# A change to a kernel

A Trainium2 kernel in raw Bass. Each change is traced through the code before it is run; then its result is given, and at the end why.

## The inputs

The reference program's inputs, by name, type and shape:

~~~text
x: float32 [2, 256, 512]
ctx_4096: float32 [2, 512, 512]
L0_attn_Wq: float32 [512, 512]
L0_attn_Wk: float32 [512, 128]
L0_attn_Wv: float32 [512, 128]
L0_attn_Wo: float32 [512, 512]
L0_xattn_Wq: float32 [512, 512]
L0_xattn_bq: float32 [512]
L0_xattn_Wk: float32 [512, 512]
L0_xattn_bk: float32 [512]
L0_ffn_w_gate: float32 [1376, 512]
L0_ffn_w_up: float32 [1376, 512]
L0_ffn_w_down: float32 [512, 1376]
~~~

## The kernel

This version passes the check below. Parts that the changes do not touch are left out, as marked.

~~~python
from contextlib import ExitStack
import numpy as np
import concourse.bass as bass
from concourse import mybir
F32 = mybir.dt.float32
F32R = mybir.dt.float32r
F16 = mybir.dt.float16
BF16 = mybir.dt.bfloat16
ALU = mybir.AluOpType
ACT = mybir.ActivationFunctionType
AX = mybir.AxisListType
P = 128
B, T, D = 2, 256, 512
TT = B * T // P
KD = D // P
HEADS, KV, DH = 32, 8, 16
GROUP = HEADS // KV
NG = B * KV
# ... lines 19 to 21 left out
IT = 11
LAST = INNER - (IT - 1) * P
QK = (HEADS + KV) * DH
# ... lines 25 to 30 stand in the diff
def inner_rows(it):
    return P if it < IT - 1 else LAST
def decoder_layer(nc, x_d, ctx_d, ctxT_d, wqkv_d, wo_d, xwq_d, xwk_d, bq_d, bk_d,
                  gate_d, up_d, down_d, ident_d, mask_d, rope_d, out_d):
    stack = ExitStack()
    with stack:
        def sb(name, shape, dt=F32, where=stack):
            return where.enter_context(nc.sbuf_tensor(name, shape, dt))
        def sb_twice(name, shape, where=stack):
            first = ExitStack()
# ... lines 41 to 43 left out
        def sem(name):
            return stack.enter_context(nc.semaphore(name))
# ... lines 46 to 48 left out
        roped_lo = sb("roped_lo", [P, 2, 2, B * T], F32R, places)
# ... lines 50 to 59 left out
        roped_hi = sb("roped_hi", [P, 2, 2, B * T], F32R, places)
# ... lines 61 to 64 left out
        wo, wo_r = sb_twice("wo", [P, KD, D])
# ... lines 66 to 72 left out
        xnT_hi = sb("xnT_hi", [P, KD, B * T], F32R, places)
        xnT_lo = sb("xnT_lo", [P, KD, B * T], F32R, places)
        tab = sb("tab", [P, 2, T], F32, places)
        places.close()
# ... lines 77 to 85 stand in the diff
        places.close()
        ctx_cols = sb("ctx_cols", [P, KD, T])
        crow = sb("crow", [P, KD, 32])
# ... lines 89 to 102 left out
        mx = sb("mx", [P, 2, 2, 2, 2])
        mT = sb("mT", [2 * GROUP, 2, P], F32R)
# ... lines 105 to 130 left out
        early = ExitStack()
        qs = sb("qs", [P, B, HEADS // 2, T], F32R, early)
        ks = sb("ks", [P, B, KV, T], F32R, early)
# ... lines 134 to 137 left out
        turned = sb("turned", [P, 2, 2, B * T], F32, before_prob)
        turned_sin = sb("turned_sin", [P, 2, B * T], F32, before_prob)
        before_prob.close()
        late = ExitStack()
        ctxT, ctx_n = [None] * B, [None] * B
        ctxT[0] = sb("ctxT0", [P, KD, CTX], F32, late)
        ctx_n[0] = sb("ctx_n0", [P, PT, D], F32, late)
        ctxT[1], ctxT1_r = sb_twice("ctxT1", [P, KD, CTX], late)
# ... lines 146 to 169 left out
        ps = stack.enter_context(nc.psum_tensor("ps", [P, 8, D], F32))
        x_in = [sem(f"x_in{t}") for t in range(TT)]
        ident_in = sem("ident_in")
        wqkv_in = [sem(f"wqkv_in{k}") for k in range(KD)]
        const_in, xw_in, wo_in, raw_in = (
            sem("const_in"), sem("xw_in"), sem("wo_in"), sem("raw_in"))
        ones_placed, k_low_copied = sem("ones_placed"), sem("k_low_copied")
        k_placed, q_placed = [sem(f"k_placed{b}") for b in range(B)], [
            [sem(f"q_placed{b}{t}") for t in range(2)] for b in range(B)]
        ctxT_in, ctx_in = [sem(f"ctxT_in{b}") for b in range(B)], [sem(f"ctx_in{b}") for b in range(B)]
        m_placed = [sem("m_placed0"), sem("m_placed1")]
        out_stored = sem("out_stored")
        consts_set, bkbc_set, k_zeroed = sem("consts_set"), sem("bkbc_set"), sem("k_zeroed")
        bkq_set = sem("bkq_set")
        up_in = [sem(f"up_in{k}") for k in range(KD)]
# ... lines 185 to 191 stand in the diff
        qkv_ps, rope_read, roped_ready = sem("qkv_ps"), sem("rope_read"), sem("roped_ready")
        hi_ready, lo_ready = sem("hi_ready"), sem("lo_ready")
        vT_sb, v_ps, v_sb = sem("vT_sb"), sem("v_ps"), sem("v_sb")
        side_full = [sem(f"side_full{s}") for s in range(4)]
        side_read = [sem(f"side_read{s}") for s in range(4)]
        column_ps, column_read = sem("column_ps"), sem("column_read")
        split_hi, split_lo, evacuated_hi = sem("split_hi"), sem("split_lo"), sem("evacuated_hi")
        smax_ps, max_done, mT_ps, m_sb = sem("smax_ps"), sem("max_done"), sem("mT_ps"), sem("m_sb")
        sT_ps, exp_done, causal_done = sem("sT_ps"), sem("exp_done"), sem("causal_done")
        pv_ps, pv_sb, oT_ps, norm_done = sem("pv_ps"), sem("pv_sb"), sem("oT_ps"), sem("norm_done")
        abs_done, inv_ready, pool_whole, dve_whole, tern_ready = (
            sem("abs_done"), sem("inv_ready"), sem("pool_whole"), sem("dve_whole"), sem("tern_ready"))
        tot_ready, dve_step = sem("tot_ready"), sem("dve_step")
        xnb_ready, hT_hi = sem("xnb_ready"), sem("hT_hi")
        gate_ps, up_ps, gate_sb, inter_ready, in_hi_ready, in_lo_ready = (
            sem("gate_ps"), sem("up_ps"), sem("gate_sb"), sem("inter_ready"),
            sem("in_hi_ready"), sem("in_lo_ready"))
        down_ps, out_ready = sem("down_ps"), sem("out_ready")
# ... lines 210 to 215 stand in the diff
                return [halves[:, :, 0:64].rearrange("p t (d g) -> p t d g", g=KV), halves[:, :, 64:P]]
            return [w[:, at:at + P].rearrange("p (z e m) -> p z e m", z=2, m=8)
                    for at in (2 * P * kind, 2 * P * kind + P)]
# ... lines 219 to 224 left out
        def slots(g):
            first = 8 * (g % 2) + 2 * (g // 2)
            return slice(first, first + 2)
        def low_weights(k):
            return wqkv_lo0[:, :] if k == 0 else wqkv_lo1[:, :] if k == 1 else wqkv_lo2[:, k - 2, :]
        def group(i):
            b, j = divmod(i, KV)
            return b, 2 * (j % 4) + j // 4
# ... lines 233 to 243 left out
        def wait_whole(eng, w, c):
            if (w, c) in POOL_CHUNKS:
                eng.wait_ge(pool_whole, POOL_CHUNKS.index((w, c)) + 1)
            else:
                eng.wait_ge(dve_whole, DVE_CHUNKS.index((w, c)) + 1)
# ... lines 249 to 251 left out
            return t if layer == 0 else TT + 4 * (t // 2) + 2 * (layer - 1) + t % 2
        BEFORE = [("a", 0, 0), ("a", 0, 1)]
# ... lines 254 to 261 stand in the diff
            ([], [], [("a", 2, 1), ("abs", 1, 0)]),
            ([], [], [("a1", 3, 0), ("abs", 1, 1)]),
# ... lines 264 to 274 stand in the diff
            ([("xT", 2, 1)], [("cc", 2)],
# ... lines 276 to 283 stand in the diff
                 ("xs", 2), ("low", "ctx", 1), ("low", "ctx", 2), ("xs", 3), ("low", "ctx", 3), ("xpT", 2),
# ... lines 285 to 291 stand in the diff
            bank_of = 2 if piece == ("sum", 2) else 0
            return ps[:, bank_of, T:T + 1]
        def column_no(piece):
            return [COLUMN_AT[n] for n in COLUMNS].index(piece) + 1
        def beside(it, slot):
            return BESIDE[it][slot]
        in_bank = ("u", "a", "c", "cc", "wo", "xT", "g", "xs", "xpT", "xo")
        SIDE_BANKS = (6, 7, 1, 0)
        side_at, used = {}, [0] * len(SIDE_BANKS)
        def take_banks(pieces, turns):
            for n, piece in enumerate([p for p in pieces if p[0] in in_bank]):
# ... lines 303 to 309 stand in the diff
                                                    for p in beside(it, slot)], (2, 3, 0))
        take_banks(AFTER, (1, 0))
        def side_bank(*piece):
            return ps[:, SIDE_BANKS[side_at[piece][0]], :]
# ... lines 314 to 316 left out
        def wait_side_read(eng, *piece):
            s, n = side_at[piece]
            eng.wait_ge(side_read[s], n + 1)
# ... lines 320 to 330 left out
        def whole(eng, unit, w, c):
# ... lines 332 to 334 left out
            rows, at, n = chunks(w)[c]
# ... lines 336 to 340 left out
        def _(sp):
# ... lines 342 to 348 left out
            for k in range(KD):
                sp.dma_start(wqkv[:, k, :], wqkv_d[k * P:(k + 1) * P, :]).then_inc(wqkv_in[k], 16)
            sp.dma_start(xwq[:, :, :], xwq_d.rearrange("(k p) n -> p k n", p=P)).then_inc(xw_in, 16)
            sp.dma_start(xwk[:, :, :], xwk_d.rearrange("(k p) n -> p k n", p=P)).then_inc(xw_in, 16)
            raw_k = raw[:, 0:KD * INNER].rearrange("p (k n) -> p k n", k=KD)
            sp.dma_start(raw_k, gate_d.rearrange("(k p) n -> p k n", p=P)).then_inc(raw_in, 16)
            sp.wait_ge(consts_set, 2)
            sp.wait_ge(k_zeroed, 2)
# ... lines 357 to 359 left out
            def scatter_k(b):
                for high, copies in ((True, (0, 2)), (False, (1,))):
                    sp.wait_ge(hi_ready if high else lo_ready, 2 * b + 2 if high else b + 1)
                    if not high:
                        sp.wait_ge(k_low_copied, b + 1)
                    for c in copies:
                        for o in range(2):
                            src = (roped_hi if high else roped_lo)[:, 0, o, b * T:(b + 1) * T]
                            sp.dma_start(ks[2 * c + o:P:8, b, :, :].bitcast(F32), src.bitcast(F32)
                                         ).then_inc(k_placed[b], 16)
            def scatter_q(pair, b, o):
# ... lines 371 to 377 stand in the diff
                                     ).then_inc(q_placed[b][pair - 1], 16)
            scatter_k(0)
# ... lines 380 to 388 left out
            def place_maxima(i):
                b, g = group(i)
                sp.wait_ge(m_sb, i + 1)
                for z in range(2):
                    sp.dma_start(qs[64 * z + 6:64 * z + 7, b, slots(g), :].bitcast(F32),
                                 mT[GROUP * z:GROUP * z + GROUP, i % 2, :].bitcast(F32)
                                 ).then_inc(m_placed[i % 2], 16)
# ... lines 396 to 430 left out
        def _(pool):
# ... lines 432 to 439 left out
            nc.gpsimd.memset(qs[:, 1, :, :].rearrange("p s q -> p (s q)").bitcast(F32), 0.0).then_inc(q_zeroed[1], 1)
            root(0)
            root(1)
            pool.wait_ge(const_in, 16 * 4)
            for c in range(2):
                for z in range(2):
                    nc.gpsimd.tensor_copy(angles[:, c, :, z, :, :], rope[:, :, c, 8 * c:8 * c + 8].unsqueeze(
                        3).broadcast_to([P, 2, 8, 8])).then_inc(angles_set, 1)
            root(2)
            root(3)
            for n in range(3 * KD):
                kind, k = divmod(n, KD)
                pool.wait_ge(w_high, n + 1)
                for to, w, high in zip(packed(kind, low_weights(k)), loaded(kind, wqkv[:, k, :]), packed(kind, wqkv_hi[:, k, :])):
                    ins = nc.gpsimd.tensor_tensor(to, w, high.bitcast(F32), ALU.subtract)
# ... lines 455 to 462 stand in the diff
            pool.wait_ge(w_low, 3 * KD)
            nc.gpsimd.tensor_scalar(bkq, xwq[:, 0, :], bqk[:, 1, 0:1], None, ALU.mult).then_inc(bkq_set, 1)
            for k in range(1, KD):
                nc.gpsimd.tensor_scalar(bkq_term, xwq[:, k, :], bqk[:, 1, k:k + 1], None, ALU.mult
                                        ).then_inc(bkq_set, 1)
                pool.wait_ge(bkq_set, 2 * k)
                nc.gpsimd.tensor_tensor(bkq, bkq, bkq_term, ALU.add).then_inc(bkq_set, 1)
# ... lines 470 to 476 left out
            for it in range(NG + 4):
                i = it - 2
                if 0 <= i < NG:
                    pool.wait_ge(exp_done, i + 1)
                    for first in (0, 4 * T):
# ... lines 482 to 484 left out
                        nc.gpsimd.affine_select(out=v, in_=v, compare_op=ALU.is_ge, fill=0.0, base=0,
                                                pattern=[[0, GROUP], [1, P]],
                                                channel_multiplier=-1).then_inc(causal_done, 1)
                side(beside(it, 0) + beside(it, 1) + beside(it, 2))
            side(AFTER)
# ... lines 490 to 496 stand in the diff
                act.wait_ge(xnT_ps, t + 1)
                nc.scalar.copy(xnT_hi[:, :, t * P:(t + 1) * P],
                               bank(t).rearrange("p (k q) -> p k q", k=KD)).then_inc(xnT_high, 1)
# ... lines 500 to 505 left out
            def high_keys(b):
                cols = slice(b * T, (b + 1) * T)
                act.wait_ge(roped_ready, 2 * b + 2)
                for to in (slice(0, 64), slice(64, P)):
                    nc.scalar.copy(roped_hi[to, 0, :, cols], turned[0:64, 0, :, cols]).then_inc(hi_ready, 1)
            def copy_low_keys(b):
                cols = slice(b * T, (b + 1) * T)
                act.wait_ge(lo_ready, b + 1)
                nc.scalar.copy(roped_lo[64:P, 0, :, cols], roped_lo[0:64, 0, :, cols].bitcast(F32)
                               ).then_inc(k_low_copied, 1)
            def values(b):
# ... lines 517 to 528 stand in the diff
                    act.wait_ge(up_in[c], 16)
                elif c == 0:
                    act.wait_ge(raw_in, 16 * [1, 0, 2 + KD][w])
                if w == 0 and c > 0:
                    act.wait_ge(abs_done, c)
                to = up_q[:, KD - 1, :] if w == 0 else tern_target(w)[0:rows, at:at + n]
                nc.scalar.activation(to, raw[0:rows, at:at + n], ACT.Abs,
                                     accum_out=part[0:rows, w, c:c + 1]).then_inc(abs_done, 1)
            def ternary(w, c):
                rows, at, n = chunks(w)[c]
# ... lines 539 to 541 left out
                nc.scalar.activation(tern_target(w)[0:rows, at:at + n], raw[0:rows, at:at + n], ACT.Sign,
                                     bias=neground[0:rows, :]).then_inc(tern_ready, 1)
            def xattn_prob(t):
# ... lines 545 to 547 left out
                nc.scalar.activation(xprob[:, t % 2, :], side_bank("xs", t), ACT.Exp, bias=xnb[:, t:t + 1],
                                     scale=D ** -0.5, accum_out=xsum[:, t:t + 1]).then_inc(side_done("xs", t), 1)
# ... lines 550 to 635 left out
            nc.scalar.mul(qs[:, 0, :, :].rearrange("p s q -> p (s q)"),
                          ones[:, 0:1].broadcast_to([P, HEADS // 2 * T]), 0.0).then_inc(q_zeroed[0], 1)
# ... lines 638 to 644 left out
            nc.scalar.copy(tab[:, :, :], bank(6).rearrange("p (c q) -> p c q", c=2)).then_inc(tab_sb, 1)
# ... lines 646 to 656 left out
            high_weights(2, 3)
            act.wait_ge(v_ps, 1)
# ... lines 659 to 672 stand in the diff
                i = it - 2
                if 0 <= i < NG:
# ... lines 675 to 681 left out
                if 0 <= i < NG:
# ... lines 683 to 685 left out
                    nc.scalar.copy(oT[:, i % 2, :], bank(7, T)).then_inc(pv_sb, 1)
# ... lines 687 to 689 left out
        def _(dve):
# ... lines 691 to 711 left out
            def low_tile(t):
                dve.wait_ge(xnT_high, t + 1)
                cols = slice(t * P, (t + 1) * P)
                nc.vector.tensor_tensor(xnT_lo[:, :, cols], bank(t).rearrange("p (k q) -> p k q", k=KD),
                                        xnT_hi[:, :, cols].bitcast(F32), ALU.subtract).then_inc(xnT_low, 1)
            def turn(src, to, to_sin, rows, blocks):
                for c, out in ((0, to), (1, to_sin)):
                    nc.vector.tensor_tensor(out, src, tab[0:rows, c, :].unsqueeze(1).broadcast_to([rows, blocks, T]),
                                            ALU.mult).then_inc(rope_read, 1)
            def rotate_keys(b):
                dve.wait_ge(qkv_ps, b + 1)
                dve.wait_ge(tab_sb, 1)
                cols = slice(b * T, (b + 1) * T)
                cos, sin = turned[0:64, 0, :, cols], turned_sin[0:64, :, cols]
                turn(ps[0:64, 4 + b, :].rearrange("p (o q) -> p o q", o=2), cos, sin, 64, 2)
                dve.wait_ge(rope_read, 2 * b + 2)
                nc.vector.tensor_tensor(cos[:, 0, :], cos[:, 0, :], sin[:, 1, :], ALU.subtract
                                        ).then_inc(roped_ready, 1)
                nc.vector.tensor_tensor(cos[:, 1, :], cos[:, 1, :], sin[:, 0, :], ALU.add).then_inc(roped_ready, 1)
            def low_keys(b):
                cols = slice(b * T, (b + 1) * T)
# ... lines 733 to 760 stand in the diff
            link(nc.vector.memset(part[:, :, :], 0.0))
            def start(t):
# ... lines 763 to 776 left out
            low_tile(3)
            rotate_keys(0)
# ... lines 779 to 792 stand in the diff
                                        ALU.mult).then_inc(column_read, 1)
                dve.wait_ge(column_read, column_no(("sum", w)))
                link(nc.vector.tensor_scalar(tot[:, w:w + 1], scl[:, w:w + 1], EPS, None, ALU.add))
                nc.vector.reciprocal(inv[:, w:w + 1], tot[:, w:w + 1]).then_inc(inv_ready, 1)
            def sum_parts(w):
                dve.wait_ge(abs_done, CH[w + 1])
                nc.vector.tensor_reduce(tot[:, w:w + 1], part[:, w, :], AX.X, ALU.add).then_inc(tot_ready, 1)
            def add_self(t):
                wait_side(dve, "wo", t)
                nc.vector.tensor_tensor(x[:, t, :], x[:, t, :], side_bank("wo", t), ALU.add
                                        ).then_inc(side_done("wo", t), 1)
                wait_side_read(dve, "wo", t)
                stats(norm_no(1, t))
            def before(layer, t):
                n = norm_no(layer, t) - 2
                if n >= TT:
                    wait_side(dve, "xT", 1 + (n - TT) % 4 // 2, tile_of(n))
                else:
# ... lines 811 to 816 stand in the diff
                if t >= 2:
                    wait_side(dve, "xpT", t - 2)
                link(nc.vector.tensor_tensor_reduce(xprob[:, t % 2, :], xn[:, norm_no(1, t) % 2, :], ubc[:, :], 1.0,
                                                    0.0, ALU.mult, ALU.add, xr[:, t:t + 1]))
                link(nc.vector.tensor_tensor(xr[:, t:t + 1], xr[:, t:t + 1], cvec[:, KD:KD + 1], ALU.add))
            def x_bias(t):
                c = slice(t, t + 1)
                wait_side(dve, "xs", t)
                link(nc.vector.tensor_reduce(xmx[:, c], side_bank("xs", t), AX.X, ALU.max))
                link(nc.vector.tensor_tensor(xmx[:, c], xmx[:, c], xr[:, c], ALU.add))
                link(nc.vector.tensor_tensor(xnb[:, c], xr[:, c], xmx[:, c], ALU.subtract))
                nc.vector.tensor_scalar(xnb[:, c], xnb[:, c], D ** -0.5, None, ALU.mult).then_inc(xnb_ready, 1)
            def add_cross(t):
                wait_side_read(dve, "xs", t)
# ... lines 831 to 843 left out
            def ffn(n):
# ... lines 845 to 864 left out
            def low_parts(piece):
# ... lines 866 to 874 left out
                elif kind == "cc":
                    cols = slice(arg[0] % 2 * P, (arg[0] % 2 + 1) * P)
# ... lines 877 to 884 left out
            def take_column(piece):
                dve.wait_ge(column_ps, column_no(piece))
                if piece[0] == "dot":
                    nc.vector.tensor_copy(cvec[:, KD:KD + 1], column(piece)).then_inc(column_read, 1)
                    return
                scale_of(piece[1])
                if piece[1] == 2:
                    link(nc.vector.tensor_tensor(out_scale[:, 0:1], scl[:, 0:1], scl[:, 1:2], ALU.mult))
                    link(nc.vector.tensor_scalar(out_scale[:, 1:2], out_scale[:, 0:1], scl[:, 2:3],
                                                 1.0 / INTER_SCALE, ALU.mult, ALU.mult))
            def side(pieces):
                for piece in pieces:
                    kind, arg = piece[0], piece[1:]
                    if kind == "low":
                        name, k = arg
                        dve.wait_ge(split_hi, SPLITS.index(arg) + 1)
# ... lines 901 to 906 left out
                    elif kind == "c":
                        wait_side(dve, *piece)
                        row = crow[:, :, :]
                        nc.vector.tensor_tensor(row, side_bank(*piece)[:, 0:KD * 32].rearrange("p (k r) -> p k r", k=KD),
                                                fold[:, :].unsqueeze(1).broadcast_to([P, KD, 32]),
                                                ALU.mult).then_inc(side_done(*piece), 1)
                        wait_side_read(dve, *piece)
                        nc.vector.tensor_reduce(cvec[:, 0:KD], row, AX.X, ALU.add).then_inc(c_ready, 1)
                    elif kind == "part":
                        sum_parts(*arg)
                    elif kind == "whole":
                        whole(dve, nc.vector, *arg)
                    elif kind == "wo":
# ... lines 920 to 925 stand in the diff
                        add_cross(*arg)
                    elif kind == "n3":
                        normalise(norm_no(2, arg[0]), lambda: before(2, arg[0]))
                    elif kind == "hl":
# ... lines 930 to 937 stand in the diff
                    dve.wait_ge(oT_ps, i + 1)
                    o = ps[:, 7, T:2 * T].rearrange("p (q h e) -> p q h e", q=2, h=GROUP)
                    link(nc.vector.reciprocal(rden[:, i % 2, :, :], o[:, :, :, DH]))
                    for q in range(2):
                        nc.vector.tensor_tensor(
                            ctx_tok[b][:, q, 4 * DH * g:4 * DH * (g + 1)].rearrange("p (h d) -> p h d", d=DH),
# ... lines 944 to 972 stand in the diff
            side(AFTER)
        @block.tensor
        def _(pe):
# ... lines 976 to 979 left out
            def tile_T(t):
                pe.wait_ge(xn_ready, t + 1)
                transpose_tile(bank(t), xn[:, t % 2, :]).then_inc(xnT_ps, 1)
# ... lines 983 to 990 left out
            def keys_high(b):
                cols = slice(b * T, (b + 1) * T)
# ... lines 993 to 1001 left out
            def keys_low(b):
                cols = slice(b * T, (b + 1) * T)
# ... lines 1004 to 1010 left out
            def project(pair):
# ... lines 1012 to 1016 left out
                for o in range(2):
                    out = bank(PAIR_BANK[pair] + o)
                    cols = slice((2 * pair + o) * P, (2 * pair + o + 1) * P)
# ... lines 1020 to 1043 left out
            def wait_side_free(*piece):
                s, n = side_at[piece]
                if n >= 1:
                    pe.wait_ge(side_read[s], n)
            def side_products(pieces):
                for piece in pieces:
                    kind, arg = piece[0], piece[1:]
                    if piece in side_at:
                        s = side_at[piece][0]
                        to = side_bank(*piece)
# ... lines 1054 to 1059 stand in the diff
                    if kind in ("a", "a1"):
                        m, half = arg
                        halved = ("a1", m, half) in HALVED
                        for k in range(KD // 2 if halved and kind == "a" else 0, KD // 2 if kind == "a1" else KD):
# ... lines 1064 to 1081 left out
                    elif kind == "wo":
# ... lines 1083 to 1085 left out
                        cols = slice(t % 2 * P, (t % 2 + 1) * P)
# ... lines 1087 to 1111 left out
                    elif kind == "xs":
# ... lines 1113 to 1117 left out
                        cols = slice(t % 2 * P, (t % 2 + 1) * P)
# ... lines 1119 to 1149 left out
            def ffn_up(n):
                b, it = divmod(n, IT)
                r = inner_rows(it)
                cols = slice(it * P, it * P + r)
# ... lines 1154 to 1204 left out
            keys_low(0)
            keys_high(1)
            keys_low(1)
# ... lines 1208 to 1219 stand in the diff
                if i % KV == 0:
                    pe.wait_ge(k_placed[b], 16 * 6)
# ... lines 1222 to 1260 stand in the diff
                if piece[0] == "dot":
                    pe.wait_ge(dot_ready, 1)
                    terms = dotp[:, :]
                else:
# ... lines 1265 to 1271 stand in the diff
                pe.wait_ge(m_placed[i % 2], 32 * (i // 2 + 1))
# ... lines 1273 to 1279 stand in the diff
                                     start=True, stop=True)
                def late(z):
                    return nc.tensor.matmul(ps[:, 5, z * T:(z + 1) * T], ks[rows[z], b, g, P:T],
                                            qs[rows[z], b, slots(g), P:T], start=True, stop=True)
                early(0)
                late(1).then_inc(second_rows, 1)
                early(1)
                pe.wait_ge(second_rows, i + 1)
                late(0).then_inc(sT_ps, 1)
# ... lines 1289 to 1296 stand in the diff
                for h in range(GROUP):
                    j = h % 2 * 2 + h // 2
                    nc.tensor.matmul(ps[32 * h:32 * h + 32, 7, 0:T], vaug[:, 2 * b, g, :],
# ... lines 1300 to 1307 left out
            def output_T(i):
                pe.wait_ge(pv_sb, i + 1)
                for q in range(2):
# ... lines 1311 to 1323 stand in the diff
                side_products(beside(it, 1))
# ... lines 1325 to 1333 stand in the diff
def kernel(**inputs):
    import concourse.bacc as _bacc
    from concourse.bass_utils import run_bass_kernel_spmd as _run
    a = {k: np.asarray(v) for k, v in inputs.items()}
    order = [(2 * n + par) * GROUP + h for n in range(KV // 2) for h in range(GROUP) for par in range(2)]
# ... lines 1339 to 1341 left out
    cos, sin = np.cos(angle), np.sin(angle)
    table = np.stack([np.concatenate([cos, cos], 1), np.concatenate([-sin, sin], 1)], 1)
    rope = np.ascontiguousarray(table.reshape(2, P, 2, DH).transpose(1, 0, 2, 3).astype(np.float32))
    mask = np.where(np.arange(P)[None, :] > np.arange(P)[:, None], np.float32(MASKED), np.float32(0)).astype(np.float32)
# ... lines 1346 to 1361 left out
~~~

## The check

Each version is built for the chip and then run in the instruction-level simulator with its race detector on. The run must end, and the outputs must be finite and agree with the reference within bounds. A version can fail by a data race, a semaphore race, a deadlock, NaN or inf, wrong values, a read of memory that it has not written, or a refusal by the build. The simulator fills memory that was never written with NaN and refuses most reads of bytes that still belong to an earlier tile.

## Change 1, to the kernel above

~~~diff
--- before.py
+++ after.py
@@ -25,6 +25,8 @@
 QKV = QK + KV * DH
 WARM_UP = 4
 MASKED = -1.0e30
+LOWEST = -3.0e38
+MAXIMA = 8
 EPS = 1e-5
 ROUND = 1.5 * 2.0 ** 23
 INTER_SCALE = 1.0 / 16
@@ -77,9 +79,7 @@
         gate_q = sb("gate_q", [P, KD, INNER], BF16)
         up_q = sb("up_q", [P, KD, INNER], BF16)
         ident = sb("ident", [P, P])
-        identb = sb("identb", [P, P], BF16)
-        maskb = sb("maskb", [P, P], BF16)
-        maskf = sb("maskf", [P, P])
+        maskf = sb("maskf", [P, 2 * P])
         rope = sb("rope", [P, 2, 2, DH])
         places = ExitStack()
         wqkv_lo0 = sb("wqkv_lo0", [P, QKV], F32R, places)
@@ -185,7 +185,7 @@
         q_zeroed = [sem("q_zeroed0"), sem("q_zeroed1")]
         dot_ready, c_ready, neground_set = sem("dot_ready"), sem("c_ready"), sem("neground_set")
         var_ready, rstd_ready, xn_ready = sem("var_ready"), sem("rstd_ready"), sem("xn_ready")
-        first_rows, second_rows = sem("first_rows"), sem("second_rows")
+        first_rows, second_rows, half_ps = sem("first_rows"), sem("second_rows"), sem("half_ps")
         xnT_ps, xnT_high, xnT_low = sem("xnT_ps"), sem("xnT_high"), sem("xnT_low")
         angles_set = sem("angles_set")
         tab_ps, tab_sb, w_high, w_low = sem("tab_ps"), sem("tab_sb"), sem("w_high"), sem("w_low")
@@ -210,6 +210,7 @@
         def bank(n, width=D):
             return ps[:, n, 0:width]
         PAIR_BANK = (4, 6, 4)
+        QUERIES = [(1, 0), (2, 0), (1, 1), (2, 1)]
         def packed(kind, w):
             if kind == 0:
                 halves = w[:, 0:2 * P].rearrange("p (t c) -> p t c", t=2)
@@ -254,8 +255,8 @@
         BESIDE = [
             ([], [], [("a1", 1, 0)]),
             ([("part", 0)], [], [("a", 1, 0)]),
-            ([("whole", 0, 0), ("whole", 0, 1)], [], [("tern", 0, 0), ("u",), ("whole", 0, 2), ("whole", 0, 3)]),
-            ([], [], [("a1", 1, 1), ("tern", 0, 1)]),
+            ([("whole", 0, 0), ("whole", 0, 1)], [], [("tern", 0, 0), ("u",), ("whole", 0, 2)]),
+            ([("whole", 0, 3)], [], [("a1", 1, 1), ("tern", 0, 1)]),
             ([], [], [("a", 1, 1), ("tern", 0, 2)]),
             ([], [], [("a", 2, 0), ("tern", 0, 3)]),
             ([], [], [("a1", 2, 1)]),
@@ -264,11 +265,10 @@
             ([], [], [("a", 3, 0), ("abs", 1, 2)]),
             ([], [("c",)], [("a", 3, 1), ("abs", 1, 3)]),
             ([("cc", 0), ("part", 1)], [("cc", 1)], [("wo", 0)]),
-            ([("whole", 1, 0), ("whole", 1, 1)], [],
-             [("tern", 1, 0), ("wo", 1), ("n2", 0), ("whole", 1, 2), ("whole", 1, 3)]),
-            ([("xT", 1, 0)], [("n2", 1)], [("xT", 1, 1), ("tern", 1, 1), ("high", "wo", 0)]),
-            ([("g", 0, 0)], [], [("tern", 1, 2), ("g", 0, 1), ("low", "wo", 0), ("high", "wo", 1)]),
-            ([("xs", 0)], [], [("xs", 1), ("tern", 1, 3), ("low", "wo", 1), ("high", "wo", 2)]),
+            ([("whole", 1, 0), ("whole", 1, 1)], [], [("tern", 1, 0), ("wo", 1)]),
+            ([("n2", 0)], [("xT", 1, 0)], [("n2", 1), ("xT", 1, 1), ("whole", 1, 2), ("tern", 1, 1), ("high", "wo", 0)]),
+            ([("g", 0, 0), ("whole", 1, 3)], [("r2", 0)], [("tern", 1, 2), ("g", 0, 1), ("r2", 1), ("high", "wo", 1)]),
+            ([("xs", 0)], [("low", "wo", 0)], [("xs", 1), ("tern", 1, 3), ("low", "wo", 1), ("high", "wo", 2)]),
             ([("low", "wo", 2)], [("xpT", 0)], [("xo", 0), ("xpT", 1), ("abs", 2, 0), ("abs", 2, 1)]),
             ([("high", "wo", 3), ("n3", 0)], [("xo", 1), ("low", "wo", 3)], [("abs", 2, 2)]),
             ([("xT", 2, 0)], [("n3", 1)], [("hl", 0), ("abs", 2, 3), ("abs", 2, 4), ("part", 2)]),
@@ -276,8 +276,8 @@
              [("hl", 1), ("cc", 3), ("whole", 2, 0), ("tern", 2, 0), ("whole", 2, 1), ("whole", 2, 2), ("tern", 2, 1),
               ("whole", 2, 3), ("whole", 2, 4), ("tern", 2, 2)]),
         ]
-        AFTER = [("wo", 2), ("tern", 2, 3), ("tern", 2, 4), ("ffn", 0), ("n2", 2), ("wo", 3), ("ffn", 1),
-                 ("xT", 1, 2), ("n2", 3), ("ffn", 2), ("high", "ctxT", 0), ("xT", 1, 3), ("high", "ctxT", 1),
+        AFTER = [("wo", 2), ("tern", 2, 3), ("tern", 2, 4), ("ffn", 0), ("n2", 2), ("r2", 2), ("wo", 3), ("ffn", 1),
+                 ("xT", 1, 2), ("n2", 3), ("r2", 3), ("ffn", 2), ("high", "ctxT", 0), ("xT", 1, 3), ("high", "ctxT", 1),
                  ("low", "ctxT", 0), ("ffn", 3), ("low", "ctxT", 1), ("high", "ctxT", 2), ("high", "ctxT", 3),
                  ("g", 1, 0), ("low", "ctxT", 2), ("low", "ctxT", 3), ("high", "ctx", 0), ("high", "ctx", 1),
                  ("g", 1, 1), ("low", "ctx", 0), ("ffn", 4), ("high", "ctx", 2), ("high", "ctx", 3),
@@ -285,7 +285,7 @@
                  ("ffn", 5), ("xpT", 3), ("xo", 2), ("ffn", 6),
                  ("n3", 2), ("xo", 3), ("xT", 2, 2), ("hl", 2), ("ffn", 7), ("ffn", 8), ("n3", 3), ("ffn", 9),
                  ("xT", 2, 3), ("hl", 3)] + [("ffn", n) for n in range(10, 2 * IT + 2)]
-        COLUMN_AT = {1: ("sum", 0), 6: ("dot",), 11: ("sum", 1), 18: ("sum", 2)}
+        COLUMN_AT = {1: ("sum", 0), 6: ("dot",), 10: ("sum", 1), 18: ("sum", 2)}
         UP_LOADS, CTX_LOAD, DOWN_LOADS = {3: (0, 1), 5: (2, 3)}, 9, {13: (0, 1), 15: (2, 3)}
         COLUMNS = sorted(COLUMN_AT)
         def column(piece):
@@ -303,7 +303,7 @@
                 s = turns[n % len(turns)]
                 side_at[piece] = (s, used[s])
                 used[s] += 1
-        take_banks(BEFORE, (0, 1))
+        take_banks(BEFORE, (2, 3))
         used_before = list(used)
         take_banks([p for it in range(NG) for slot in range(3) for p in beside(it, slot)] + beside(NG, 0), (0,))
         take_banks(beside(NG, 1) + beside(NG, 2) + [p for it in range(NG + 1, NG + 4) for slot in range(3)
@@ -371,7 +371,8 @@
                 if o == 0 and pair == 1:
                     sp.wait_ge(q_zeroed[b], 1)
                 for high, copies in ((True, (0, 1)), (False, (2,))):
-                    sp.wait_ge(hi_ready if high else lo_ready, 2 * pair + o + (3 if high else 1))
+                    n = QUERIES.index((pair, b))
+                    sp.wait_ge(hi_ready if high else lo_ready, (4 if high else 2) + n + 1)
                     src = (roped_hi if high else roped_lo)[:, pair % 2, o, b * T:(b + 1) * T]
                     for c in copies:
                         sp.dma_start(qs[2 * c + o:P:8, b, 8 * (pair - 1):8 * pair, :].bitcast(F32), src.bitcast(F32)
@@ -455,8 +456,7 @@
                 ins.then_inc(w_low, 1)
             pool.wait_ge(const_in, 16 * 4)
             pool.wait_ge(ident_in, 16)
-            nc.gpsimd.tensor_copy(identb[:, :], ident[:, :]).then_inc(bkbc_set, 1)
-            nc.gpsimd.tensor_copy(maskb[:, :], maskf[:, :]).then_inc(bkbc_set, 1)
+            nc.gpsimd.memset(maskf[:, 0:P], 0.0).then_inc(bkbc_set, 1)
             nc.gpsimd.tensor_copy(bqbc[:, :, :], bqk[:, 0, :].unsqueeze(2).broadcast_to([P, KD, 32])
                                   ).then_inc(bkbc_set, 1)
             pool.wait_ge(xw_in, 32)
@@ -490,7 +490,7 @@
         @block.scalar
         def _(act):
             act.dma_start(rope[:, :, :, :], rope_d).then_inc(const_in, 16)
-            act.dma_start(maskf[:, :], mask_d).then_inc(const_in, 16)
+            act.dma_start(maskf[:, P:2 * P], mask_d).then_inc(const_in, 16)
             act.dma_start(bqk[:, 0, :], bq_d).then_inc(const_in, 16)
             act.dma_start(bqk[:, 1, :], bk_d).then_inc(const_in, 16)
             def tile_T(t):
@@ -517,12 +517,13 @@
                 act.wait_ge(qkv_ps, b + 1)
                 nc.scalar.copy(vT[64:P, b, :, :], ps[64:P, 4 + b, :].rearrange("p (o q) -> p o q", o=2)
                                ).then_inc(vT_sb, 1)
-            def high_roped(pair, o):
-                act.wait_ge(roped_ready, 2 * pair + o + 3)
-                if pair == 2:
-                    for b in range(B):
-                        act.wait_ge(k_placed[b], 16 * 6)
-                nc.scalar.copy(roped_hi[:, pair % 2, o, :], turned[:, pair % 2, o, :]).then_inc(hi_ready, 1)
+            def high_roped(pair, b):
+                act.wait_ge(roped_ready, 4 + 2 * QUERIES.index((pair, b)) + 2)
+                if pair == 2 and b == 0:
+                    for kb in range(B):
+                        act.wait_ge(k_placed[kb], 16 * 6)
+                cols = slice(b * T, (b + 1) * T)
+                nc.scalar.copy(roped_hi[:, pair % 2, :, cols], turned[:, pair % 2, :, cols]).then_inc(hi_ready, 1)
             def sum_abs(w, c):
                 rows, at, n = chunks(w)[c]
                 if w == 1:
@@ -659,14 +660,14 @@
             nc.scalar.copy(vaug[:, :, :, 0:DH], bank(3).rearrange("p (t g d) -> p t g d", t=TT, g=KV)
                            ).then_inc(v_sb, 1)
             high_roped(1, 0)
-            high_roped(1, 1)
             sum_abs(0, 0)
-            sum_abs(0, 1)
             high_roped(2, 0)
             side(BEFORE[0:1])
-            high_roped(2, 1)
+            sum_abs(0, 1)
+            high_roped(1, 1)
             side(BEFORE[1:2])
             sum_abs(0, 2)
+            high_roped(2, 1)
             sum_abs(0, 3)
             for it in range(NG + 4):
                 side(beside(it, 0))
@@ -733,28 +734,31 @@
                 dve.wait_ge(hi_ready, 2 * b + 1)
                 nc.vector.tensor_tensor(roped_lo[0:64, 0, :, cols], turned[0:64, 0, :, cols],
                                         roped_hi[0:64, 0, :, cols].bitcast(F32), ALU.subtract).then_inc(lo_ready, 1)
-            def rotate(pair):
+            def rotate(pair, b):
                 s = pair % 2
                 first = PAIR_BANK[pair]
+                n = QUERIES.index((pair, b))
                 dve.wait_ge(qkv_ps, 2 * pair + 2)
-                if pair == 2:
+                if pair == 2 and b == 0:
                     dve.wait_ge(hi_ready, 4)
-                cos, sin = turned[:, s, :, :], turned_sin[:, :, :]
-                turn(ps[:, first:first + 2, :].rearrange("p o (b q) -> p (o b) q", b=B),
-                     cos.rearrange("p o (b q) -> p (o b) q", b=B), sin.rearrange("p o (b q) -> p (o b) q", b=B), P, 2 * B)
-                dve.wait_ge(rope_read, 2 * pair + 4)
+                cols = slice(b * T, (b + 1) * T)
+                cos, sin = turned[:, s, :, cols], turned_sin[:, :, cols]
+                if n >= 2:
+                    dve.wait_ge(roped_ready, 4 + 2 * (n - 2) + 2)
+                turn(ps[:, first:first + 2, cols], cos, sin, P, 2)
+                dve.wait_ge(rope_read, 4 + 2 * n + 2)
                 nc.vector.tensor_tensor(cos[:, 0, :], cos[:, 0, :], sin[:, 1, :], ALU.subtract
                                         ).then_inc(roped_ready, 1)
                 nc.vector.tensor_tensor(cos[:, 1, :], cos[:, 1, :], sin[:, 0, :], ALU.add).then_inc(roped_ready, 1)
-            def low_roped(pair):
+            def low_roped(pair, b):
                 s = pair % 2
-                for o in range(2):
-                    dve.wait_ge(hi_ready, 2 * pair + o + 3)
-                    if pair == 2 and o == 0:
-                        for b in range(B):
-                            dve.wait_ge(k_placed[b], 16 * 6)
-                    nc.vector.tensor_tensor(roped_lo[:, s, o, :], turned[:, s, o, :],
-                                            roped_hi[:, s, o, :].bitcast(F32), ALU.subtract).then_inc(lo_ready, 1)
+                dve.wait_ge(hi_ready, 4 + QUERIES.index((pair, b)) + 1)
+                if pair == 2 and b == 0:
+                    for kb in range(B):
+                        dve.wait_ge(k_placed[kb], 16 * 6)
+                cols = slice(b * T, (b + 1) * T)
+                nc.vector.tensor_tensor(roped_lo[:, s, :, cols], turned[:, s, :, cols],
+                                        roped_hi[:, s, :, cols].bitcast(F32), ALU.subtract).then_inc(lo_ready, 1)
             def zero_keys(b):
                 nc.vector.memset(ks[:, b, :, :].rearrange("p g q -> p (g q)").bitcast(F32), 0.0).then_inc(k_zeroed, 1)
             zero_keys(0)
@@ -779,14 +783,18 @@
             low_keys(0)
             rotate_keys(1)
             low_keys(1)
-            rotate(1)
-            low_roped(1)
+            rotate(1, 0)
+            low_roped(1, 0)
+            rotate(2, 0)
+            low_roped(2, 0)
             dve.wait_ge(const_in, 16 * 4)
             dve.wait_ge(ident_in, 16)
             nc.vector.tensor_tensor_reduce(stat[:, 0, 0:KD], bqk[:, 0, :], bqk[:, 1, :], 1.0, 0.0,
                                            ALU.mult, ALU.add, dotp[:, :]).then_inc(dot_ready, 1)
-            rotate(2)
-            low_roped(2)
+            rotate(1, 1)
+            low_roped(1, 1)
+            rotate(2, 1)
+            low_roped(2, 1)
             link(nc.vector.tensor_reduce(fold[:, :], ident[:, :].rearrange("p (j r) -> p r j", r=32), AX.X, ALU.add))
             def scale_of(w):
                 nc.vector.tensor_scalar(scl[:, w:w + 1], column(("sum", w)), 1.0 / (D * INNER), None,
@@ -811,6 +819,7 @@
                     dve.wait_ge(xnT_ps, n + 1)
             def cross_input(t):
                 normalise(norm_no(1, t), lambda: before(1, t))
+            def cross_bias(t):
                 wait_side_read(dve, "u")
                 dve.wait_ge(column_read, column_no(("dot",)))
                 dve.wait_ge(xn_ready, xn_count(norm_no(1, t)))
@@ -920,6 +929,8 @@
                         add_self(*arg)
                     elif kind == "n2":
                         cross_input(*arg)
+                    elif kind == "r2":
+                        cross_bias(*arg)
                     elif kind == "xs":
                         x_bias(*arg)
                     elif kind == "xo":
@@ -930,8 +941,28 @@
                         h_low(arg[0])
                     elif kind == "ffn":
                         ffn(*arg)
+            def row_max(i, z, h, late):
+                if late:
+                    scores, mask = ps[:, z, h * T:(h + 1) * T], maskf[:, :]
+                else:
+                    scores, mask = ps[:, 2, (2 * z + h) * P:(2 * z + h + 1) * P], maskf[:, P:2 * P]
+                nc.vector.tensor_tensor_reduce(scores, scores, mask, 1.0, LOWEST, ALU.add, ALU.max,
+                                               mx[:, i % 2, z, h, late:late + 1]).then_inc(max_done, 1)
+            def read_maxima(i):
+                dve.wait_ge(mT_ps, i + 1)
+                if i in COLUMN_AT:
+                    dve.wait_ge(column_ps, column_no(COLUMN_AT[i]))
+                if i >= 2:
+                    dve.wait_ge(m_placed[i % 2], 32 * (i // 2))
+                nc.vector.tensor_scalar(mT[:, i % 2, :], ps[0:2 * GROUP, 0, 0:P], -1.0, None, ALU.mult
+                                        ).then_inc(m_sb, 1)
+                if i in COLUMN_AT:
+                    take_column(COLUMN_AT[i])
             dve.wait_ge(consts_set, 3)
+            dve.wait_ge(bkbc_set, 1)
             for it in range(NG + 4):
+                if 0 <= it - 1 < NG:
+                    read_maxima(it - 1)
                 i = it - 4
                 if 0 <= i < NG:
                     b, g = group(i)
@@ -944,29 +975,20 @@
                             o[:, q, :, 0:DH],
                             rden[:, i % 2, q, :].unsqueeze(2).broadcast_to([P, GROUP, DH]),
                             ALU.mult).then_inc(norm_done, 1)
-                i = it
-                if i < NG:
-                    dve.wait_ge(smax_ps, i + 1)
-                    if i >= 2:
-                        dve.wait_ge(mT_ps, i - 1)
-                    nc.vector.tensor_reduce(mx[:, i % 2, :, :, 0], bank(2).rearrange("p (z h k) -> p z h k", z=2, h=2),
-                                            AX.X, ALU.max).then_inc(max_done, 1)
-                    nc.vector.tensor_reduce(mx[:, i % 2, :, :, 1],
-                                            ps[:, 0:2, :].rearrange("p z (h k) -> p z h k", h=2),
-                                            AX.X, ALU.max).then_inc(max_done, 1)
+                if it < NG:
+                    if it >= 2:
+                        dve.wait_ge(mT_ps, it - 1)
+                    dve.wait_ge(half_ps, it + 1)
+                    row_max(it, 1, 0, 1)
+                    row_max(it, 1, 1, 1)
+                    dve.wait_ge(smax_ps, it + 1)
+                    for z in range(2):
+                        for h in range(2):
+                            row_max(it, z, h, 0)
+                    row_max(it, 0, 0, 1)
+                    row_max(it, 0, 1, 1)
                 side(beside(it, 0))
                 side(beside(it, 1))
-                i = it
-                if i < NG:
-                    dve.wait_ge(mT_ps, i + 1)
-                    if it in COLUMN_AT:
-                        dve.wait_ge(column_ps, column_no(COLUMN_AT[it]))
-                    if i >= 2:
-                        dve.wait_ge(m_placed[i % 2], 32 * (i // 2))
-                    nc.vector.tensor_scalar(mT[:, i % 2, :], ps[0:2 * GROUP, 0, 0:P], -1.0, None, ALU.mult
-                                            ).then_inc(m_sb, 1)
-                if it in COLUMN_AT and it < NG:
-                    take_column(COLUMN_AT[it])
                 side(beside(it, 2))
                 if it in COLUMN_AT and it >= NG:
                     take_column(COLUMN_AT[it])
@@ -1054,6 +1076,10 @@
                         wait_side_free(*piece)
                     if kind in ("u", "a", "c"):
                         pe.wait_ge(xw_in, 32)
+                    if piece in side_at and side_at[piece] == (0, 0):
+                        pe.wait_ge(rope_read, 12)
+                    if kind == "a1" and side_at[("a", *arg)] == (0, 0):
+                        pe.wait_ge(rope_read, 12)
                     if kind == "a1":
                         to = side_bank("a", *arg)
                         wait_side_free("a", *arg)
@@ -1208,12 +1234,21 @@
             project(1)
             values_T()
             project(2)
-            pe.wait_ge(rope_read, 6)
             side_products(BEFORE)
-            def scores_by_query(i):
+            rows = [slice(64 * z, 64 * z + 64) for z in range(2)]
+            def early_rows(i, z, h):
                 b, g = group(i)
-                s = slots(g).start
+                return nc.tensor.matmul(ps[:, 2, (2 * z + h) * P:(2 * z + h + 1) * P],
+                                        qs[rows[z], b, slots(g).start + h, 0:P], ks[rows[z], b, g, 0:P],
+                                        start=True, stop=True)
+            def late_rows(i, z, h):
+                b, g = group(i)
+                return nc.tensor.matmul(ps[:, z, h * T:(h + 1) * T], qs[rows[z], b, slots(g).start + h, P:T],
+                                        ks[rows[z], b, g, :], start=True, stop=True)
+            def scores_first_half(i):
+                b, g = group(i)
                 if i == 0:
+                    pe.wait_ge(side_read[2], used_before[2])
                     pe.wait_ge(tab_sb, 1)
                     pe.wait_ge(v_sb, 1)
                     pe.wait_ge(ones_placed, 16 * 2)
@@ -1222,39 +1257,25 @@
                 if i % 4 == 0:
                     pe.wait_ge(q_placed[b][g % 2], 16 * 6)
                 if i >= 1:
-                    pe.wait_ge(max_done, 2 * i)
-                tri = maskb[:, :].unsqueeze(1)
-                rows = [slice(64 * z, 64 * z + 64) for z in range(2)]
-                def mask_late(z):
-                    nc.tensor.matmul(bank(z).rearrange("p (h k) -> p h k", h=2)[:, :, P:2 * P], identb[:, :],
-                                     tri.broadcast_to([P, 2, P]), start=True, stop=False, skip_group_check=True)
-                def early(z, h):
-                    return nc.tensor.matmul(ps[:, 2, (2 * z + h) * P:(2 * z + h + 1) * P], qs[rows[z], b, s + h, 0:P],
-                                            ks[rows[z], b, g, 0:P], start=False, stop=True, skip_group_check=True)
-                def late(z, h):
-                    nc.tensor.matmul(ps[:, z, h * T:(h + 1) * T], qs[rows[z], b, s + h, P:T],
-                                     ks[rows[z], b, g, :], start=False, stop=True, skip_group_check=True)
-                nc.tensor.matmul(bank(2).rearrange("p (h k) -> p h k", h=4), identb[:, :],
-                                 tri.broadcast_to([P, 4, P]), start=True, stop=False, skip_group_check=True)
-                mask_late(1)
-                early(0, 0)
-                late(1, 0)
-                early(0, 1).then_inc(first_rows, 1)
-                late(1, 1)
-                if i >= 4:
-                    output_T(i - 4)
-                if i >= 1:
+                    pe.wait_ge(max_done, MAXIMA * (i - 1) + 6)
+                early_rows(i, 0, 0)
+                late_rows(i, 1, 0)
+                early_rows(i, 0, 1).then_inc(first_rows, 1)
+                late_rows(i, 1, 1).then_inc(half_ps, 1)
+            def scores_second_half(i):
+                if i == 0:
+                    pe.wait_ge(side_read[3], used_before[3])
+                else:
                     pe.wait_ge(m_sb, i)
-                if i - 1 in COLUMN_AT:
-                    pe.wait_ge(column_read, column_no(COLUMN_AT[i - 1]))
-                mask_late(0)
-                late(0, 0)
-                late(0, 1)
+                    if i - 1 in COLUMN_AT:
+                        pe.wait_ge(column_read, column_no(COLUMN_AT[i - 1]))
+                late_rows(i, 0, 0)
                 pe.wait_ge(first_rows, i + 1)
-                early(1, 0)
-                early(1, 1).then_inc(smax_ps, 1)
+                early_rows(i, 1, 0)
+                late_rows(i, 0, 1)
+                early_rows(i, 1, 1).then_inc(smax_ps, 1)
             def maxima_T(i):
-                pe.wait_ge(max_done, 2 * (i + 1))
+                pe.wait_ge(max_done, MAXIMA * (i + 1))
                 nc.tensor.transpose(ps[0:2 * GROUP, 0, 0:P], mx[:, i % 2, :, :, :].rearrange("p z h q -> p (z h q)"),
                                     ident[:, :]).then_inc(mT_ps, 1)
             def column_sum(piece):
@@ -1265,7 +1286,7 @@
                     pe.wait_ge(tot_ready, piece[1] + 1)
                     terms = tot[:, piece[1]:piece[1] + 1]
                     if piece == ("sum", 2):
-                        pe.wait_ge(max_done, 2 * NG)
+                        pe.wait_ge(max_done, MAXIMA * NG)
                 nc.tensor.matmul(column(piece), ones[:, :], terms, start=True, stop=True).then_inc(column_ps, 1)
             def scores_by_key(i):
                 b, g = group(i)
@@ -1273,7 +1294,7 @@
                 if i >= 1:
                     pe.wait_ge(exp_done, i)
                 else:
-                    pe.wait_ge(rope_read, 8)
+                    pe.wait_ge(rope_read, 12)
                 rows = [slice(64 * z, 64 * z + 64) for z in range(2)]
                 def early(z):
                     nc.tensor.matmul(bank(3 + z), ks[rows[z], b, g, 0:P], qs[rows[z], b, slots(g), :],
@@ -1289,8 +1310,6 @@
             def weighted_values(i):
                 b, g = group(i)
                 pe.wait_ge(causal_done, 2 * (i + 1))
-                if i == 0:
-                    pe.wait_ge(side_read[1], used_before[1])
                 if i >= 1:
                     pe.wait_ge(pv_sb, i)
                     pe.wait_ge(norm_done, 2 * i)
@@ -1311,13 +1330,19 @@
                     mm = nc.tensor.transpose(ps[:, 7, T + q * P:T + (q + 1) * P], oT[:, i % 2, q * P:(q + 1) * P],
                                              ident[:, :])
                 mm.then_inc(oT_ps, 1)
-            pe.wait_ge(bkbc_set, 3)
+            pe.wait_ge(bkbc_set, 2)
             pe.wait_ge(consts_set, 3)
             for it in range(NG + 4):
                 if it < NG:
-                    scores_by_query(it)
-                elif it - 4 < NG:
+                    scores_first_half(it)
+                if 0 <= it - 1 < NG:
+                    maxima_T(it - 1)
+                    if it - 1 in COLUMN_AT:
+                        column_sum(COLUMN_AT[it - 1])
+                if 0 <= it - 4 < NG:
                     output_T(it - 4)
+                if it < NG:
+                    scores_second_half(it)
                 side_products(beside(it, 0))
                 if 0 <= it - 2 < NG:
                     scores_by_key(it - 2)
@@ -1325,9 +1350,7 @@
                 if 0 <= it - 3 < NG:
                     weighted_values(it - 3)
                 side_products(beside(it, 2))
-                if it < NG:
-                    maxima_T(it)
-                if it in COLUMN_AT:
+                if it in COLUMN_AT and it >= NG:
                     column_sum(COLUMN_AT[it])
             pe.wait_ge(norm_done, 2 * NG)
             side_products(AFTER)
~~~

### Trace

**Step 1. The hunks, in order.**
- Constants `LOWEST` and `MAXIMA = 8`.
- `identb` and `maskb` go; `maskf` grows to `[P, 2 * P]`.
- Semaphore `half_ps` is added. `QUERIES` orders (pair, b).
- `BESIDE`: `whole`, `n2`, `xT` and `low wo` pieces move, and `r2` pieces appear. `AFTER` gains `r2`.
- `COLUMN_AT`: `("sum", 1)` moves from 11 to 10.
- `BEFORE` takes side slots 2 and 3 (banks 1 and 0) in place of 0 and 1 (banks 6 and 7).
- SP `scatter_q`: thresholds on `hi_ready`/`lo_ready` follow `QUERIES`.
- Pool: `memset(maskf[:, 0:P])` replaces two copies on `bkbc_set`.
- ACT: mask DMA goes to `maskf[:, P:2 * P]`; `high_roped(pair, b)`; the preamble is reordered.
- DVE: `rotate`/`low_roped` per (pair, b); `cross_bias` is split off; `row_max` and `read_maxima` are added. The maxima read moves to the top of the next trip.
- PE: waits on `rope_read` 12; scores are split into halves without mask matmuls; `maxima_T` and `column_sum` move to the next trip.

**Step 2. Space and mask.** Removed per partition: 256 + 256 bytes (two BF16 `[P, P]`). Added: 512 bytes in `maskf`. The net is zero. Zeros come from Pool before its first `bkbc_set` increment, and DVE has `dve.wait_ge(bkbc_set, 1)`. The mask half comes by DMA under `const_in`, which DVE waited on at `16 * 4` before its loop. `row_max` uses 128 columns with `maskf[:, P:2 * P]` and 256 with `maskf[:, :]`; the shapes agree. Its operands are one PSUM input, one SBUF input and an F32 PSUM output, which the Trainium skill's PSUM page allows on VectorE. `bkbc_set` on PE drops from 3 to 2, matching one fewer Pool increment before `bqbc`. Any later wait on it is left out.

**Step 3. Rotation counters.** Keys leave `rope_read` = 4, `roped_ready` = 4, `hi_ready` = 4, `lo_ready` = 2. For n = 0..3, `rotate` waits on `rope_read` 6, 8, 10, 12; `high_roped` waits on `roped_ready` 6, 8, 10, 12; `low_roped` waits on `hi_ready` 5, 6, 7, 8. Each matches the increments in that order.

Could `rotate(2, 0)` overwrite `turned_sin` columns still being read by `rotate(1, 0)`? `low_roped(1, 0)` waits on `hi_ready` 5, which ACT raises only after `roped_ready` 6, so the reads are over. For n = 3 the same chain runs through `hi_ready` 7 and `roped_ready` 10. Most of SP's order of scatter calls is left out.

**Step 4. Banks before the loop.** `BEFORE` writes banks 1 and 0. Group 0 takes bank 1 after `side_read[2]` at `used_before[2]` = 1 and bank 0 after `side_read[3]` at 1. Bank 6, still a projection bank, is first written by `("a1", 1, 0)` at trip 0. `("a", 1, 0)` is the first loop piece in slot 0, so `side_at` is (0, 0) and `pe.wait_ge(rope_read, 12)` applies. Banks 3 to 5 for `scores_by_key(0)` wait on 12 as well. The removed `rope_read` 6 wait is thereby replaced.

**Step 5. Score halves.** DVE's eight increments per group are: late z=1 (1, 2), early (3 to 6), late z=0 (7, 8). `scores_first_half(i)` rewrites banks 1 and 2 after `MAXIMA * (i - 1) + 6`, that is 6 at i = 1 and 78 at i = 10. Those six have finished, since VectorE's queue is strict FIFO. The scores rewrite bank 0 only after `m_sb` reaches i, plus `column_read` when the previous group is in `COLUMN_AT`.

Can two row tiles meet in bank 2? z=1 early rows come after `pe.wait_ge(first_rows, i + 1)`, attached to the last z=0 early matmul. Banks 0 and 1 each see one row tile of scores. `mx[:, i % 2]` is guarded by `mT_ps` at `it - 1`. No collision is visible here.

**Step 6. The moved maxima read, ordinary trip.** At trip 1, PE runs `scores_first_half(1)`, then `maxima_T(0)` after `max_done` 8, then waits on `m_sb` 1. DVE opens trip 1 with `read_maxima(0)`, waiting on `mT_ps` 1, and raises `m_sb` to 1. Every DVE increment that PE needs in trip 1 up to `maxima_T(0)` came in trip 0, so this advances.

At trip 4 and after, DVE's normalisation waits on `oT_ps`, and PE issues `output_T(it - 4)` before its `m_sb` wait. That closes too.

**Step 7. Column pieces.** Which trips feed them? `COLUMNS` is [1, 6, 10, 18].
- i = 1: PE does `column_sum(("sum", 0))` in trip 2 and needs `tot_ready` 1. `("part", 0)` stands at index 1, slot 0, so DVE ran it in trip 1.
- i = 6: the dot needs `dot_ready`, raised before the loop.
- i = 10: PE does `column_sum(("sum", 1))` in trip 11, right after `maxima_T(10)`, and has `pe.wait_ge(tot_ready, piece[1] + 1)`, that is 2.

`("part", 1)` is in `([("cc", 0), ("part", 1)], [("cc", 1)], [("wo", 0)])`. Counting the list: indices 0 to 6 are the first hunk's entries, 7 and 8 the `("a", 2, 1)` and `("a1", 3, 0)` lines, 9 the `("a", 3, 0)` line, 10 the `("c",)` line. So this entry is index 11, slot 0.

**Step 8. Trip 11 by hand.** DVE begins with `read_maxima(10)`. After `mT_ps` 11, since 10 is in `COLUMN_AT`, it meets `dve.wait_ge(column_ps, column_no(COLUMN_AT[i]))`, with `column_no` = 3. `column_ps` is 2 then, from sum 0 and dot. The third increment is attached to PE's matmul for `("sum", 1)`, which stands behind `tot_ready` 2.

Could `tot_ready` already be 2? The printed increment is in `sum_parts`, called by DVE's `side` for `part` pieces; one has run. The second is in `side(beside(11, 0))`, below `read_maxima(10)` in the same DVE stream and so not reached. `scale_of` also writes `tot`, but through `link`, and it runs inside `take_column`, after the blocked wait.

DVE waits on PE's column, and PE waits on DVE's sum. Neither can move; ACT and Pool cannot raise either count in the printed code. Before the change, the column was at trip 11 and DVE took it after `side(beside(11, 0))`, so the order was sound.

**Step 9. Remaining places.** `("sum", 2)` at 18 is taken at the end of trip 18, after `("part", 2)` in slot 2. `r2` for tile 0 at trip 14 precedes `x_bias(0)` at trip 15. `whole` 0,3 at trip 3 precedes `tern` 0,3 at trip 5. Nothing there fails earlier.

**Step 10. Weighing.** The cycle of step 8 is independent of timing. Trips 0 to 10 show no race, and the new operands look buildable. The forecast is a deadlock at trip 11: DVE on `column_ps` 3, PE on `tot_ready` 2. The remaining doubt is the left-out lines.

Verdict before the run: it deadlocks (chance of passing: 4 in 100).

### Result

The version deadlocked.

~~~text
DeadlockException: Deadlock detected!
simulate(): machine quiescent with 26 timeline(s) still parked — deadlock:
  core 0 I-1144: parked on SemWait { wait: SyncWait { sync_type: semaphore, id: 171, ant_name: Some("column_ps"), wait_mode: sem_ge_imm, wait_value: Some(3), wait_reg: None }, receive_overhead_ns: 11 }
  core 0 I-175: parked on SemWait { wait: SyncWait { sync_type: semaphore, id: 179, ant_name: Some("m_sb"), wait_mode: sem_ge_imm, wait_value: Some(11), wait_reg: None }, receive_overhead_ns: 0 }
  core 0 I-2274: parked on SemWait { wait: SyncWait { sync_type: semaphore, id: 192, ant_name: Some("tot_ready"), wait_mode: sem_ge_imm, wait_value: Some(2), wait_reg: None }, receive_overhead_ns: 29 }
  core 0 I-320: parked on SemWait { wait: SyncWait { sync_type: semaphore, id: 181, ant_name: Some("exp_done"), wait_mode: sem_ge_imm, wait_value: Some(10), wait_reg: None }, receive_overhead_ns: 35 }
[cut]
~~~

## Trying a fix

Step 8 found it: DVE parks on `column_ps` 3, PE on `tot_ready` 2 and on `m_sb` 11. The key 10 for `("sum", 1)` is the slip; with 11 the column follows `("part", 1)` by one trip, as `("sum", 0)` follows `("part", 0)`.

~~~diff
--- before.py
+++ after.py
@@ -286,5 +286,5 @@
                  ("n3", 2), ("xo", 3), ("xT", 2, 2), ("hl", 2), ("ffn", 7), ("ffn", 8), ("n3", 3), ("ffn", 9),
                  ("xT", 2, 3), ("hl", 3)] + [("ffn", n) for n in range(10, 2 * IT + 2)]
-        COLUMN_AT = {1: ("sum", 0), 6: ("dot",), 10: ("sum", 1), 18: ("sum", 2)}
+        COLUMN_AT = {1: ("sum", 0), 6: ("dot",), 11: ("sum", 1), 18: ("sum", 2)}
         UP_LOADS, CTX_LOAD, DOWN_LOADS = {3: (0, 1), 5: (2, 3)}, 9, {13: (0, 1), 15: (2, 3)}
         COLUMNS = sorted(COLUMN_AT)
~~~

PE now issues the column in trip 12, after DVE raised `tot_ready` to 2 in trip 11, slot 0. DVE takes it at the top of trip 12, before `("whole", 1, 0)` needs the scale. `column_no` stays 3 and no space changes. The risk is a second fault in trips 12 to 18 that the deadlock hid, in the moved `n2`, `r2` or `low` pieces, whose code is partly left out. Chance of passing: 85 in 100.

The patched version passed the check.

The run confirms that the cycle is gone and that the check finds no second fault behind it; the patched version was not run on a chip. The try gave one wait to the wrong engine: PE was parked on `tot_ready` 2 alone, since a stream stops at one wait, and `m_sb` 11 is SP's wait in `place_maxima(10)`, which follows from DVE's block. The patch cures the fault and gives up only the earlier trip for `("sum", 1)`. Moving `("part", 1)` to the end of trip 10, slot 2, behind `("abs", 1, 3)`, would keep 10, but was not run. No hunk was tested alone.

## Why change 1 failed

An engine's stream stops at a wait, so an increment that stands later in the same stream cannot satisfy it. The rule comes from the code. Before the change the entry was 11, and DVE took the column below `side(beside(it, 0))` of that trip. With 10, the old order would have deadlocked too, in trip 10.

A chip would hang too, since the Trainium skill's page on debugging hangs lists unsatisfiable semaphore waits as a cause; not run.

The trace in hindsight. The forecast was right, and by the real cause. Steps 7 and 8 decided it, and they hold; step 5's 78 at i = 10 recounts correctly. The result settles step 10's doubt about left-out lines as far as this cycle goes. The order of SP's scatter calls in step 3 and later waits on `bkbc_set` in step 2 rested on left-out lines; the patched version keeps the change's printed lines there and passes.

To carry over. When a change moves a consuming wait, or shifts the table entry that places it, recompute in which trip and slot the same engine produces what that wait needs, for every entry of the table.
